# A change to a kernel

A Trainium2 kernel in raw Bass. Each change is traced through the code before it is run; then its result is given, and at the end why.

## The kernel

This version passes the check below.

~~~python
from contextlib import ExitStack
import numpy as np
import concourse.bass as bass
import concourse.mybir as mybir
ALU = mybir.AluOpType
ACT = mybir.ActivationFunctionType
F32 = mybir.dt.float32
F32R = mybir.dt.float32r
F16 = mybir.dt.float16
I32 = mybir.dt.int32
P = 128
TABLES = 26
FIELDS = TABLES + 1
SLOTS = 32
TILES_PER_BLOCK = 4
BLOCK = TILES_PER_BLOCK * P
QUAD = 4
GROUPS = P // QUAD
BATCH = 4
BATCHES = GROUPS // BATCH
COLS = FIELDS - 1
PAIRS = FIELDS * (FIELDS - 1) // 2
CHUNKS = 3
PC = PAIRS // CHUNKS
assert PC * CHUNKS == PAIRS and PC <= P
SELECTED = [7, 12, 13, 22, 23, 24, 25]
NS = len(SELECTED)
SELECTED_ROWS = 1000
CELLS = 8
CP = SELECTED_ROWS // CELLS
LEAD = 4
RING = 8
EARLY = 3
assert NS * CELLS % RING == 0
def in_runs(fields, longest):
    out = []
    for f in fields:
        if out and out[-1][-1] == f - 1 and len(out[-1]) < longest:
            out[-1].append(f)
        else:
            out.append([f])
    return out
LOTS = in_runs([t + 1 for t in range(TABLES) if t not in SELECTED], 4)
SELECTED_RUNS = in_runs([t + 1 for t in SELECTED], NS)
NL = len(LOTS)
FIRST, BETWEEN, LAST = (
    {(0, 0): [("t", 0)], (0, 1): [("t", 1)], (0, 2): [("t", 2)], (0, 3): [("t", 3), ("t", 4)],
     (0, 4): [("t", 5), ("t", 6), ("d", 0)],
     (1, 1): [("p", 0)], (1, 4): [("s", 0)], (2, 2): [("s", 1)], (3, 0): [("s", 2)]},
    {(0, 0): [("u", 3)], (0, 1): [("u", 4)], (0, 2): [("u", 5)], (0, 3): [("u", 6)], (0, 4): [("d", 0)],
     (1, 0): [("r", 0), ("p", 0)], (1, 1): [("r", 1)], (1, 2): [("s", 0)], (1, 4): [("r", 2)],
     (2, 0): [("r", 3)], (2, 2): [("r", 4)], (2, 4): [("s", 1)],
     (3, 0): [("r", 5)], (3, 2): [("r", 6)], (3, 3): [("s", 2)]},
    {(0, 0): [("u", 3)], (0, 1): [("u", 4)], (0, 2): [("u", 5)], (0, 3): [("u", 6)],
     (1, 0): [("r", 0)], (1, 1): [("r", 1)], (1, 2): [("r", 2)], (1, 3): [("r", 3)],
     (1, 4): [("r", 4)], (2, 0): [("r", 5)], (2, 1): [("r", 6)],
     (3, 1): [("h", 0)], (3, 2): [("h", 1)], (3, 3): [("h", 2), ("h", 3)]},
)
def batches_at(work, j, n):
    if j == 0 or work is LAST and j >= 2:
        return list(range(BATCHES)) if n == 0 else []
    return [m for m in range(BATCHES) if m * NL // BATCHES == n]
def run_width(f):
    return COLS if f == 0 else COLS // 2
def pair_loads():
    loads, at = [], 0
    for f in range(FIELDS - 1):
        width, c, row = run_width(f), at // PC, at % PC
        assert row + width <= PC
        if loads and loads[-1][2:4] == [width, c]:
            loads[-1][1] += 1
        else:
            loads.append([f, 1, width, c, row])
        at += width
    assert at == PAIRS
    return loads
LOADS = pair_loads()
def pair_order():
    order = []
    for f in range(FIELDS - 1):
        for cell in range(f * FIELDS, f * FIELDS + run_width(f)):
            a, b = sorted((cell // COLS, cell % COLS + 1))
            order.append(a * (2 * FIELDS - a - 1) // 2 + b - a - 1)
    assert sorted(order) == list(range(PAIRS))
    return order
def dlrm_tower(nc, r_dense_features, ids, tables, W_top1, b_top1, W_top2, b_top2, W_top3, out):
    B = r_dense_features.shape[0]
    N1, N2 = W_top1.shape[1], W_top2.shape[1]
    TILES = B // P
    BLOCKS = TILES // TILES_PER_BLOCK
    C1, C2 = N1 // P, N2 // P
    assert B == BLOCKS * BLOCK and W_top1.shape[0] == 2 * P + PAIRS
    assert all(tables[t].shape[0] == SELECTED_ROWS == CP * CELLS for t in SELECTED)
    ids_v = ids.rearrange("(p t) f -> p t f", p=P)
    x_v = r_dense_features.rearrange("(p t) d -> p (t d)", p=P)
    out_v = out.rearrange("(p t) o -> p (t o)", p=P)
    gram_dram = nc.dram_tensor("gram_dram", [TILES_PER_BLOCK, FIELDS * COLS, P], F32, kind="Internal").ap()
    with ExitStack() as ctx:
        def sb(name, shape, dt=F32):
            return ctx.enter_context(nc.sbuf_tensor(name, shape, dt))
        def pb(name, shape):
            return ctx.enter_context(nc.psum_tensor(name, shape, F32))
        def sem(name):
            return ctx.enter_context(nc.semaphore(name))
        ids_all = sb("ids_all", [P, TILES, TABLES], I32)
        ids_now = sb("ids_now", [P, TILES_PER_BLOCK, TABLES], I32)
        ids_float = sb("ids_float", [P, NS, TILES])
        diagonal = sb("diagonal", [P, 2, TILES_PER_BLOCK, P], F16)
        ones_half = sb("ones_half", [P, P], F16)
        row_int = sb("row_int", [P, CELLS], I32)
        row_of = sb("row_of", [P, CELLS])
        xT = sb("xT", [P, BLOCKS, BLOCK])
        rows = sb("rows", [P, 2, TABLES - NS, P])
        table_hi = sb("table_hi", [P, NS, CELLS, P], F32R)
        table_lo = sb("table_lo", [P, NS, CELLS, P], F32R)
        spread = sb("spread", [P, 2, BLOCK], F16)
        onehot = sb("onehot", [P, RING, BLOCK], F32R)
        chosen = sb("chosen", [P, EARLY + NS, BLOCK])
        eT = sb("eT", [P, 2, GROUPS, QUAD, SLOTS])
        gram = sb("gram", [P, 2, COLS, GROUPS])
        pairs = sb("pairs", [P, CHUNKS, BLOCK])
        w1d = sb("w1d", [P, N1])
        w1p = sb("w1p", [P, CHUNKS, N1])
        w2 = sb("w2", [P, C1, N2])
        w3 = sb("w3", [P, C2])
        b1 = sb("b1", [P, C1])
        b2 = sb("b2", [P, C2])
        h1T = sb("h1T", [P, C1, BLOCK])
        h2T = sb("h2T", [P, C2, BLOCK])
        y_all = sb("y_all", [P, TILES])
        ident = sb("ident", [P, P])
        ident_half = sb("ident_half", [P, P], F16)
        x_rows = chosen[:, :, :].rearrange("p k s -> p (k s)")[:, 0:TILES * P]
        raw = [h2T[:, :, :].rearrange("p c s -> p (c s)"),
               pairs[:, 0:2, :].rearrange("p c s -> p (c s)")]
        w1x = h1T[:, 0:2, :]
        turned = [pb(f"turned{i}", [P, 4, P]) for i in range(2)]
        product = [pb(f"product{i}", [P, 512]) for i in range(2)]
        layer_ps = [pb(f"layer_ps{i}", [P, 512]) for i in range(2)]
        spread_ps = pb("spread_ps", [P, TILES_PER_BLOCK, P])
        chosen_ps = pb("chosen_ps", [P, 512])
        ids_in = sem("ids_in")
        x_in = sem("x_in")
        w_in = sem("w_in")
        raw_in = [sem(f"raw_in{i}") for i in range(2)]
        ident_clear = sem("ident_clear")
        ident_ready = sem("ident_ready")
        row_int_ready = sem("row_int_ready")
        row_of_ready = sem("row_of_ready")
        ident_half_ready = sem("ident_half_ready")
        ids_float_ready = sem("ids_float_ready")
        ones_ready = sem("ones_ready")
        diagonals_made = sem("diagonals_made")
        ids_copied = sem("ids_copied")
        table_hi_ready = sem("table_hi_ready")
        table_lo_ready = sem("table_lo_ready")
        landed = [[sem(f"landed{i}_{n}") for n in range(NL)] for i in range(2)]
        lots_turned = sem("lots_turned")
        pads_clear = sem("pads_clear")
        w1d_ready = sem("w1d_ready")
        xT_filled = [sem("xT_filled_dve"), sem("xT_filled_act")]
        spread_ready = sem("spread_ready")
        spread_out = sem("spread_out")
        onehots_made = sem("onehots_made")
        onehots_used = sem("onehots_used")
        chosen_out = sem("chosen_out")
        eT_filled = [sem("eT_filled_dve"), sem("eT_filled_act")]
        eT_rest = sem("eT_rest")
        products_ready = sem("products_ready")
        products_out = [sem("products_out_dve"), sem("products_out_act")]
        gram_stored = sem("gram_stored")
        pairs_in = [sem(f"pairs_in{t}") for t in range(TILES_PER_BLOCK)]
        layer_ready = sem("layer_ready")
        layer_out = [sem("layer_out_dve"), sem("layer_out_act")]
        out_done = sem("out_done")
        pool_passed = sem("pool_passed")
        sp_passed = sem("sp_passed")
        LOTS_PER_BLOCK = NL * TILES_PER_BLOCK
        BATCHES_PER_BLOCK = BATCHES * TILES_PER_BLOCK
        CELLS_PER_BLOCK = NS * CELLS
        LAYERS = C1 + C2 + 1
        DVE_LAYERS, ACT_LAYERS = (LAYERS + 1) // 2, LAYERS // 2
        WEIGHTS = 7
        assert LOTS_PER_BLOCK % 2 == 0 and C1 % 2 == 0
        row_slot = {f: n for n, f in enumerate(f for lot in LOTS for f in lot)}
        def wait(eng, semaphore, b, per_block, more):
            if isinstance(b, int) and per_block * b + more <= 0:
                return
            eng.wait_ge(semaphore, b * per_block + more)
        def lots_of(j, who):
            return [n for n in range(NL) if (NL * j + n) % 2 == who]
        T = TILES_PER_BLOCK
        WHOLE, HEAD, MIDDLE, TAIL = (0, T), (0, T - 2), (T - 2, T - 1), (T - 1, T)
        LATE_RUNS = ((BLOCKS, MIDDLE), (BLOCKS + 1, TAIL))
        def samples_of(tiles):
            return (tiles[1] - tiles[0]) * P
        def chosen_slot(b, k):
            return 2 * k + b % 2 if k < EARLY else EARLY + k
        def all_blocks(eng, steps):
            steps(0, FIRST)
            with eng.Fori(1, BLOCKS - 1) as b:
                steps(b, BETWEEN)
            steps(BLOCKS - 1, LAST)
        block = ctx.enter_context(nc.Block())
        @block.sync
        def _(sp):
            sp.dma_start(ids_all[:, :, :], ids_v).then_inc(ids_in, 16)
            sp.dma_start(x_rows, x_v).then_inc(x_in, 16)
            for k, t in enumerate(SELECTED):
                if k >= 2:
                    sp.wait_ge(table_hi_ready, k - 1)
                    sp.wait_ge(table_lo_ready, k - 1)
                sp.dma_start(raw[k % 2][0:CP, :], tables[t].rearrange("(p c) d -> p (c d)", p=CP))\
                  .then_inc(raw_in[k % 2], 16)
            sp.dma_start(w1x[:, 0, :], W_top1[0:P, :]).then_inc(w_in, 16)
            sp.dma_start(w1x[:, 1, :], W_top1[P + PAIRS:2 * P + PAIRS, :]).then_inc(w_in, 16)
            sp.dma_start(w1p[0:PC, :, :], W_top1[P:P + PAIRS, :].rearrange("(c p) n -> p c n", p=PC))\
              .then_inc(w_in, 16)
            sp.dma_start(w2[:, :, :], W_top2.rearrange("(c p) n -> p c n", p=P)).then_inc(w_in, 16)
            sp.dma_start(w3[:, :], W_top3.rearrange("(c p) o -> p (c o)", p=P),
                         allow_slow_non_contiguous=True).then_inc(w_in, 16)
            sp.dma_start(b1[:, :], b_top1.rearrange("(c p) -> p c", p=P),
                         allow_slow_non_contiguous=True).then_inc(w_in, 16)
            sp.dma_start(b2[:, :], b_top2.rearrange("(c p) -> p c", p=P),
                         allow_slow_non_contiguous=True).then_inc(w_in, 16)
            def steps(b):
                for t in range(TILES_PER_BLOCK):
                    for who in range(2):
                        wait(sp, products_out[who], b, BATCHES_PER_BLOCK, BATCHES * (t + 1))
                    sp.sem_inc(sp_passed, 1)
                    wait(sp, pairs_in[t], b, 16 * len(LOADS), 0)
                    sp.sem_inc(sp_passed, 1)
                    cells = gram_dram[t].rearrange("(f g) (i q) -> i f g q", g=COLS, i=QUAD)
                    for i in range(QUAD):
                        sp.dma_start(cells[i], gram[SLOTS * i:SLOTS * i + FIELDS, t % 2, :, :])\
                          .then_inc(gram_stored, 16)
                    wait(sp, gram_stored, b, 16 * QUAD * TILES_PER_BLOCK, 16 * QUAD * (t + 1))
                    sp.sem_inc(sp_passed, 1)
                    if t == 1:
                        wait(sp, layer_ready, b, LAYERS, C1 + 1 - LAYERS)
                        sp.sem_inc(sp_passed, 1)
                        bring_back(0)
                    if t >= 1:
                        bring_back(t)
            def bring_back(t):
                cells = gram_dram[t]
                for f0, fields, width, c, row in LOADS:
                    sp.dma_start(pairs[row:row + fields * width, c, t * P:(t + 1) * P],
                                 cells[f0 * FIELDS:f0 * FIELDS + max(width, fields * FIELDS), :]
                                 .rearrange("(f w) s -> f w s", f=fields)[:, 0:width]).then_inc(pairs_in[t], 16)
            steps(0)
            with sp.Fori(1, BLOCKS) as b:
                steps(b)
            sp.wait_ge(layer_out[0], (BLOCKS + 2) * DVE_LAYERS + 1)
            sp.dma_start(out_v, y_all[:, :]).then_inc(out_done, 16)
            sp.wait_ge(out_done, 16)
        @block.gpsimd
        def _(pool):
            nc.gpsimd.memset(ident[:, :], 0.0).then_inc(ident_clear, 1)
            pool.wait_ge(ident_clear, 1)
            nc.gpsimd.affine_select(out=ident[:, :], in_=ident[:, :], compare_op=ALU.not_equal, fill=1.0,
                                    base=0, pattern=[[-1, P]], channel_multiplier=1).then_inc(ident_ready, 1)
            nc.gpsimd.iota(row_int[:, :], pattern=[[1, CELLS]], base=0, channel_multiplier=CELLS)\
              .then_inc(row_int_ready, 1)
            pool.wait_ge(ids_in, 16)
            def steps(b):
                for j in range(TILES_PER_BLOCK):
                    wait(pool, lots_turned, b, LOTS_PER_BLOCK, BLOCKS + NL * (j - 3))
                    nc.gpsimd.tensor_copy(ids_now[:, j, :], ids_all[:, bass.ds(b * TILES_PER_BLOCK + j, 1), :])\
                      .then_inc(ids_copied, 1)
                    for n, lot in enumerate(LOTS):
                        if n == 0:
                            wait(pool, ids_copied, b, TILES_PER_BLOCK, j + 1)
                        wait(pool, lots_turned, b, LOTS_PER_BLOCK, BLOCKS + NL * (j - 2) + n + 1)
                        pool.sem_inc(pool_passed, 1)
                        for f in lot:
                            nc.gpsimd.indirect_dma_start(
                                out=rows[:, j % 2, row_slot[f], :], out_offset=None, in_=tables[f - 1],
                                in_offset=bass.IndirectOffsetOnAxis(ap=ids_now[:, j, f - 1:f], axis=0),
                            ).then_inc(landed[j % 2][n], 16)
            steps(0)
            with pool.Fori(1, BLOCKS) as b:
                steps(b)
        def copy_lot(eng, copy, who, b, j, n):
            if n == lots_of(j, who)[0]:
                wait(eng, products_ready, b, BATCHES_PER_BLOCK, BATCHES * (j - 1))
            f0, k = LOTS[n][0], len(LOTS[n])
            wait(eng, lots_turned, b, LOTS_PER_BLOCK, BLOCKS + NL * j + n + 1)
            copy(eT[:, j % 2, :, :, f0:f0 + k].rearrange("p q i f -> p i q f"),
                 turned[who][:, 0:k, :].rearrange("p f (i q) -> p i q f", i=QUAD)).then_inc(eT_filled[who], 1)
        def copy_products(eng, copy, who, b, j, batches):
            for m in batches:
                if m == 0:
                    wait(eng, gram_stored, b, 16 * QUAD * TILES_PER_BLOCK, 16 * QUAD * (j - 1))
                wait(eng, products_ready, b, BATCHES_PER_BLOCK, j * BATCHES + m + 1)
                for i in (2 * who, 2 * who + 1):
                    part = slice(SLOTS * i, SLOTS * (i + 1))
                    src = product[m % 2][part, 0:BATCH * QUAD * COLS]\
                        .rearrange("p (k i g) -> p k i g", k=BATCH, i=QUAD)[:, :, i, :]
                    dst = gram[part, j % 2, :, m * BATCH:(m + 1) * BATCH].rearrange("p g k -> p k g")
                    last = copy(dst, src)
                last.then_inc(products_out[who], 1)
        def result_of(c, tiles):
            n = samples_of(tiles)
            if c < C1:
                return h1T[:, c, 0:n], b1[:, c:c + 1]
            return h2T[:, c - C1, 0:n], b2[:, c - C1:c - C1 + 1]
        def bank_of(c, who, last_run):
            if last_run and c in (2, 3):
                return turned[who][:, :, :].rearrange("p t s -> p (t s)")
            return layer_ps[who][:, :]
        @block.vector
        def _(dve):
            nc.vector.memset(eT[:, :, :, :, FIELDS:SLOTS].rearrange("p t q i f -> p (t q i) f"), 0.0)\
              .then_inc(pads_clear, 1)
            dve.wait_ge(row_int_ready, 1)
            nc.vector.tensor_copy(row_of[:, :], row_int[:, :]).then_inc(row_of_ready, 1)
            dve.wait_ge(ident_ready, 1)
            nc.vector.tensor_copy(ident_half[:, :], ident[:, :]).then_inc(ident_half_ready, 1)
            dve.wait_ge(ids_in, 16)
            for k, t in enumerate(SELECTED):
                nc.vector.tensor_copy(ids_float[:, k, :], ids_all[:, :, t]).then_inc(ids_float_ready, 1)
            dve.wait_ge(row_of_ready, 1)
            for k in range(0, BLOCKS, 2):
                dve.wait_ge(lots_turned, k + 1)
                nc.vector.tensor_copy(xT[:, k, :], turned[0][:, :, :].rearrange("p t s -> p (t s)"))\
                  .then_inc(xT_filled[0], 1)
            for who in range(2):
                dve.wait_ge(xT_filled[who], BLOCKS // 2)
            def make_onehots(b, k, cells):
                for c in cells:
                    if c == 0:
                        wait(dve, spread_out, b, NS, k + 1)
                    wait(dve, onehots_used, b, CELLS_PER_BLOCK, k * CELLS + c + 1 - RING)
                    nc.vector.tensor_scalar(onehot[:, (k * CELLS + c) % RING, :], spread[:, k % 2, :], row_of[:, c:c + 1], None,
                                            ALU.is_equal).then_inc(onehots_made, 1)
            def select(b, k):
                make_onehots(b, k, range(LEAD, CELLS))
                if k + 1 < NS:
                    make_onehots(b, k + 1, range(LEAD))
            def lower_part(k):
                dve.wait_ge(table_hi_ready, k + 1)
                nc.vector.tensor_tensor(table_lo[0:CP, k, :, :].rearrange("p c d -> p (c d)"), raw[k % 2][0:CP, :],
                                        table_hi[0:CP, k, :, :].rearrange("p c d -> p (c d)").bitcast(F32),
                                        ALU.subtract).then_inc(table_lo_ready, 1)
            def take_in(k):
                make_onehots(0, k, range(LEAD, CELLS))
                if k + 1 < NS:
                    lower_part(k + 1)
                    make_onehots(0, k + 1, range(LEAD))
            nc.vector.memset(ones_half[:, :], 1.0).then_inc(ones_ready, 1)
            lower_part(0)
            make_onehots(0, 0, range(LEAD))
            def fill_rest(b, j):
                wait(dve, products_ready, b, BATCHES_PER_BLOCK, BATCHES * (j - 1))
                if j == 0:
                    wait(dve, chosen_out, b, NS, NS)
                nc.vector.tensor_copy(
                    eT[:, j % 2, :, :, 0].rearrange("p q i -> p i q"),
                    xT[:, bass.ds(b, 1), j * P:(j + 1) * P].rearrange("p o (i q) -> p (o i) q", i=QUAD))
                for k, f in enumerate(f for run in SELECTED_RUNS for f in run):
                    last = nc.vector.tensor_copy(
                        eT[:, j % 2, :, :, f].rearrange("p q i -> p i q"),
                        chosen[:, bass.ds(chosen_slot(b, k), 1), j * P:(j + 1) * P]
                        .rearrange("p o (i q) -> p (o i) q", i=QUAD))
                last.then_inc(eT_rest, 1)
            def steps(b, work):
                for j in range(TILES_PER_BLOCK):
                    for n in range(NL):
                        if n in lots_of(j, 0):
                            copy_lot(dve, nc.vector.tensor_copy, 0, b, j, n)
                        if n == 1 and j > 0:
                            fill_rest(b, j)
                        for kind, c in work.get((j, n), []):
                            if kind == "t":
                                take_in(c)
                            if kind == "u":
                                select(b, c)
                            if kind == "s":
                                select(b + 1, c)
                            if kind == "r" and c % 2 == 0:
                                result(b - 1, c, b - 1, WHOLE)
                            if kind == "h" and c % 2 == 0:
                                result(b, c, b, HEAD)
                        if work is not FIRST or j > 0:
                            copy_products(dve, nc.vector.tensor_copy, 0, b, j - 1, batches_at(work, j, n))
                        if ("p", 0) in work.get((j, n), []):
                            make_onehots(b + 1, 0, range(LEAD))
                    if j == 0:
                        fill_rest(b, j)
                    if work is FIRST and j == 0:
                        dve.wait_ge(w_in, 16 * WEIGHTS)
                        nc.vector.tensor_tensor(w1d[:, :], w1x[:, 0, :], w1x[:, 1, :], ALU.add)\
                          .then_inc(w1d_ready, 1)
            def result(p, c, b, tiles):
                n = samples_of(tiles)
                wait(dve, layer_ready, p, LAYERS, c + 2)
                bank = bank_of(c, 0, tiles is TAIL)
                if c < C1 + C2:
                    dst, bias = result_of(c, tiles)
                    nc.vector.tensor_scalar(dst, bank[:, 0:n], bias, 0.0, ALU.add, ALU.max)\
                      .then_inc(layer_out[0], 1)
                else:
                    nc.vector.tensor_copy(y_all[:, bass.ds(b * TILES_PER_BLOCK + tiles[0], n // P)],
                                          bank[:, 0:n // P]).then_inc(layer_out[0], 1)
            all_blocks(dve, steps)
            copy_products(dve, nc.vector.tensor_copy, 0, BLOCKS - 1, TILES_PER_BLOCK - 1, range(BATCHES))
            for c in range(C1, LAYERS, 2):
                result(BLOCKS - 1, c, BLOCKS - 1, HEAD)
            for p, tiles in LATE_RUNS:
                for c in range(0, LAYERS, 2):
                    result(p, c, BLOCKS - 1, tiles)
        @block.scalar
        def _(act):
            for k in range(1, BLOCKS, 2):
                act.wait_ge(lots_turned, k + 1)
                nc.scalar.copy(xT[:, k, :], turned[1][:, :, :].rearrange("p t s -> p (t s)"))\
                  .then_inc(xT_filled[1], 1)
            def make_diagonal(b, k):
                wait(act, spread_ready, b, NS, k - 1)
                for t in range(TILES_PER_BLOCK):
                    last = nc.scalar.activation(diagonal[:, k % 2, t, :], ident_half[:, :], ACT.Copy,
                                                scale=ids_float[:, k, bass.ds(b * TILES_PER_BLOCK + t, 1)])
                last.then_inc(diagonals_made, 1)
            def copy_spread(b, k):
                wait(act, spread_ready, b, NS, k + 1)
                wait(act, onehots_made, b, CELLS_PER_BLOCK, (k - 1) * CELLS)
                nc.scalar.copy(spread[:, k % 2, :], spread_ps[:, :, :].rearrange("p t s -> p (t s)"))\
                  .then_inc(spread_out, 1)
            def copy_chosen(b, k):
                wait(act, onehots_used, b, CELLS_PER_BLOCK, (k + 1) * CELLS)
                if k in (0, EARLY):
                    wait(act, eT_rest, b, TILES_PER_BLOCK, -TILES_PER_BLOCK if k < EARLY else 0)
                nc.scalar.copy(chosen[:, bass.ds(chosen_slot(b, k), 1), :].rearrange("p o s -> p (o s)"),
                               chosen_ps[:, :]).then_inc(chosen_out, 1)
            def select(b, k):
                if k + 1 < NS:
                    copy_spread(b, k + 1)
                if k + 2 < NS:
                    make_diagonal(b, k + 2)
                copy_chosen(b, k)
            def split(k):
                act.wait_ge(raw_in[k % 2], 16 * (k // 2 + 1))
                nc.scalar.copy(table_hi[0:CP, k, :, :].rearrange("p c d -> p (c d)"), raw[k % 2][0:CP, :])\
                  .then_inc(table_hi_ready, 1)
            act.wait_ge(ident_half_ready, 1)
            act.wait_ge(ids_float_ready, NS)
            make_diagonal(0, 0)
            make_diagonal(0, 1)
            copy_spread(0, 0)
            split(0)
            def result(p, c, b, tiles):
                wait(act, layer_ready, p, LAYERS, c + 2)
                dst, bias = result_of(c, tiles)
                bank = bank_of(c, 1, tiles is TAIL)
                nc.scalar.activation(dst, bank[:, 0:samples_of(tiles)], ACT.Relu, bias=bias)\
                  .then_inc(layer_out[1], 1)
            def steps(b, work):
                for j in range(TILES_PER_BLOCK):
                    for n in range(NL):
                        if n in lots_of(j, 1):
                            copy_lot(act, nc.scalar.copy, 1, b, j, n)
                        for kind, c in work.get((j, n), []):
                            if kind == "t":
                                if c + 1 < NS:
                                    split(c + 1)
                                select(0, c)
                            if kind == "p":
                                copy_spread(b + 1, 0)
                            if kind == "u":
                                select(b, c)
                            if kind == "s":
                                select(b + 1, c)
                            if kind == "r" and c % 2 == 1:
                                result(b - 1, c, b - 1, WHOLE)
                            if kind == "h" and c % 2 == 1:
                                result(b, c, b, HEAD)
                        if work is not FIRST or j > 0:
                            copy_products(act, nc.scalar.copy, 1, b, j - 1, batches_at(work, j, n))
                        if ("d", 0) in work.get((j, n), []):
                            make_diagonal(b + 1, 0)
                            make_diagonal(b + 1, 1)
                if work is FIRST:
                    act.wait_ge(w_in, 16 * WEIGHTS)
            all_blocks(act, steps)
            copy_products(act, nc.scalar.copy, 1, BLOCKS - 1, TILES_PER_BLOCK - 1, range(BATCHES))
            for c in range(C1 + 1, LAYERS, 2):
                result(BLOCKS - 1, c, BLOCKS - 1, HEAD)
            for p, tiles in LATE_RUNS:
                for c in range(1, LAYERS, 2):
                    result(p, c, BLOCKS - 1, tiles)
        @block.tensor
        def _(pe):
            for who in range(2):
                pe.sem_inc(layer_out[who], 1)
            pe.sem_inc(layer_ready, 1)
            pe.wait_ge(ident_ready, 1)
            pe.wait_ge(x_in, 16)
            for k in range(BLOCKS):
                if k >= 2:
                    pe.wait_ge(xT_filled[k % 2], k // 2)
                for t in range(TILES_PER_BLOCK):
                    T = k * TILES_PER_BLOCK + t
                    last = nc.tensor.transpose(turned[k % 2][:, t, :], x_rows[:, T * P:(T + 1) * P], ident[:, :])
                last.then_inc(lots_turned, 1)
            for who in range(2):
                pe.wait_ge(xT_filled[who], BLOCKS // 2)
            def spread_ids(b, k):
                wait(pe, spread_out, b, NS, k)
                wait(pe, diagonals_made, b, NS, k + 1)
                nc.tensor.matmul(spread_ps[:, :, :].rearrange("p t s -> p (t s)"), ones_half[:, :],
                                 diagonal[:, k % 2, :, :].rearrange("p t s -> p (t s)"),
                                 start=True, stop=True).then_inc(spread_ready, 1)
            def select(b, k):
                if k + 1 < NS:
                    spread_ids(b, k + 1)
                wait(pe, chosen_out, b, NS, k)
                for c in range(CELLS):
                    wait(pe, onehots_made, b, CELLS_PER_BLOCK, k * CELLS + c + 1)
                    for part in (table_hi, table_lo):
                        last = nc.tensor.matmul(chosen_ps[:, :], part[0:CP, k, c, :], onehot[0:CP, (k * CELLS + c) % RING, :],
                                                start=(c == 0 and part is table_hi),
                                                stop=(c == CELLS - 1 and part is table_lo))
                    last.then_inc(onehots_used, 1)
            def transpose_lot(b, j, n):
                lot = LOTS[n]
                wait(pe, landed[j % 2][n], b, 32 * len(lot), 16 * len(lot) * (j // 2 + 1))
                who, before = (NL * j + n) % 2, (NL * j + n) // 2
                wait(pe, eT_filled[who], b, LOTS_PER_BLOCK // 2, before)
                for k, f in enumerate(lot):
                    last = nc.tensor.transpose(turned[who][:, k, :], rows[:, j % 2, row_slot[f], :], ident[:, :])
                last.then_inc(lots_turned, 1)
            def multiply(b, j, batches):
                if 0 in batches:
                    for who in range(2):
                        wait(pe, eT_filled[who], b, LOTS_PER_BLOCK // 2,
                             sum(len(lots_of(t, who)) for t in range(j + 1)))
                    wait(pe, eT_rest, b, TILES_PER_BLOCK, j + 1)
                for m in batches:
                    for who in range(2):
                        wait(pe, products_out[who], b, BATCHES_PER_BLOCK, j * BATCHES + m - 1)
                    for k in range(BATCH):
                        q = m * BATCH + k
                        last = nc.tensor.matmul(product[m % 2][:, k * QUAD * COLS:(k + 1) * QUAD * COLS],
                                                eT[:, j % 2, q, :, :].rearrange("p i f -> p (i f)"),
                                                eT[:, j % 2, q, :, 1:FIELDS], start=True, stop=True)
                    last.then_inc(products_ready, 1)
            def pairs_back(b, tiles):
                for t in range(*tiles):
                    wait(pe, pairs_in[t], b, 16 * len(LOADS), 16 * len(LOADS))
            def dense_of(b, tiles):
                return xT[:, bass.ds(b, 1), tiles[0] * P:tiles[1] * P].rearrange("p o s -> p (o s)")
            def pairs_of(k, tiles):
                return pairs[0:PC, k, tiles[0] * P:tiles[1] * P]
            def first_layer_at_once(p, b, tiles):
                n = samples_of(tiles)
                for c in range(C1):
                    if c < 2:
                        wait(pe, layer_out[c], p, (DVE_LAYERS, ACT_LAYERS)[c], 1)
                    nc.tensor.matmul(bank_of(c, c % 2, True)[:, 0:n], w1d[:, c * P:(c + 1) * P],
                                     dense_of(b, tiles), start=True, stop=False)
                pairs_back(b, tiles)
                for c in range(C1):
                    for k in range(CHUNKS):
                        last = nc.tensor.matmul(bank_of(c, c % 2, True)[:, 0:n],
                                                w1p[0:PC, k, c * P:(c + 1) * P],
                                                pairs_of(k, tiles), start=False, stop=(k == CHUNKS - 1))
                    last.then_inc(layer_ready, 1)
            def result(p, c, b, tiles):
                n = samples_of(tiles)
                done = {0: DVE_LAYERS, 1: ACT_LAYERS}
                if c < C1:
                    wait(pe, layer_out[c % 2], p, done[c % 2], c // 2 + 1)
                    units = slice(c * P, (c + 1) * P)
                    nc.tensor.matmul(layer_ps[c % 2][:, 0:n], w1d[:, units], dense_of(b, tiles),
                                     start=True, stop=False)
                    if c == 0:
                        pairs_back(b, tiles)
                    for k in range(CHUNKS):
                        last = nc.tensor.matmul(layer_ps[c % 2][:, 0:n], w1p[0:PC, k, units],
                                                pairs_of(k, tiles), start=False, stop=(k == CHUNKS - 1))
                elif c < C1 + C2:
                    for who in range(2):
                        most = C1 // 2 if who != c % 2 else c // 2
                        wait(pe, layer_out[who], p, done[who], most + 1)
                    for k in range(C1):
                        last = nc.tensor.matmul(layer_ps[c % 2][:, 0:n], w2[:, k, (c - C1) * P:(c - C1 + 1) * P],
                                                h1T[:, k, 0:n], start=(k == 0), stop=(k == C1 - 1))
                else:
                    for who in range(2):
                        wait(pe, layer_out[who], p, done[who], (C1 + C2) // 2 + 1)
                    for t in range(n // P):
                        for k in range(C2):
                            last = nc.tensor.matmul(layer_ps[0][:, t:t + 1], h2T[:, k, t * P:(t + 1) * P],
                                                    w3[:, k:k + 1], start=(k == 0), stop=(k == C2 - 1))
                last.then_inc(layer_ready, 1)
            def take_in(k):
                pe.wait_ge(table_hi_ready, k + 1)
                pe.wait_ge(table_lo_ready, k + 1)
                select(0, k)
            pe.wait_ge(ones_ready, 1)
            pe.wait_ge(pads_clear, 1)
            spread_ids(0, 0)
            def steps(b, work):
                for j in range(TILES_PER_BLOCK):
                    for n in range(NL):
                        transpose_lot(b, j, n)
                        for kind, c in work.get((j, n), []):
                            if kind == "t":
                                take_in(c)
                            if kind == "p":
                                spread_ids(b + 1, 0)
                            if kind == "u":
                                select(b, c)
                            if kind == "s":
                                select(b + 1, c)
                            if kind == "r":
                                result(b - 1, c, b - 1, WHOLE)
                            if kind == "h":
                                result(b, c, b, HEAD)
                        if work is not FIRST or j > 0:
                            multiply(b, j - 1, batches_at(work, j, n))
                if work is FIRST:
                    pe.wait_ge(w_in, 16 * WEIGHTS)
                    pe.wait_ge(w1d_ready, 1)
            all_blocks(pe, steps)
            multiply(BLOCKS - 1, TILES_PER_BLOCK - 1, range(BATCHES))
            for c in range(C1, LAYERS):
                result(BLOCKS - 1, c, BLOCKS - 1, HEAD)
            for c in range(LAYERS):
                result(BLOCKS, c, BLOCKS - 1, MIDDLE)
            first_layer_at_once(BLOCKS + 1, BLOCKS - 1, TAIL)
            for c in range(C1, LAYERS):
                result(BLOCKS + 1, c, BLOCKS - 1, TAIL)
    return nc
def kernel(**inputs):
    import concourse.bacc as bacc
    from concourse.bass_utils import run_bass_kernel_spmd
    names = ["r_dense_features", "ids"] + [f"tbl_{t}" for t in range(TABLES)] + \
            ["W_top1", "b_top1", "W_top2", "b_top2", "W_top3"]
    nc = bacc.Bacc("TRN2", target_bir_lowering=False, num_devices=1)
    arrays, aps = {}, {}
    for name in names:
        a = np.ascontiguousarray(inputs[name])
        if name == "W_top1":
            a = a[np.concatenate([np.arange(P), P + np.array(pair_order()), np.arange(P + PAIRS, a.shape[0])])]
        arrays[f"in_{name}"] = a
        aps[name] = nc.dram_tensor(f"in_{name}", a.shape, mybir.dt.from_np(a.dtype), kind="ExternalInput").ap()
    out = nc.dram_tensor("out_y", [inputs["ids"].shape[0], 1], F32, kind="ExternalOutput").ap()
    dlrm_tower(nc, aps["r_dense_features"], aps["ids"], [aps[f"tbl_{t}"] for t in range(TABLES)],
               aps["W_top1"], aps["b_top1"], aps["W_top2"], aps["b_top2"], aps["W_top3"], out)
    return run_bass_kernel_spmd(nc, [arrays], core_ids=[0]).results[0]["out_y"]
~~~

## The check

Each version is built for the chip and then run in the instruction-level simulator with its race detector on. The run must end, and the outputs must be finite and agree with the reference within bounds. A version can fail by a data race, a semaphore race, a deadlock, NaN or inf, wrong values, a read of memory that it has not written, or a refusal by the build. The simulator fills memory that was never written with NaN and refuses most reads of bytes that still belong to an earlier tile.

## Change 1, to the kernel above

~~~diff
--- before.py
+++ after.py
@@ -11,7 +11,6 @@
 P = 128
 TABLES = 26
 FIELDS = TABLES + 1
-SLOTS = 32
 TILES_PER_BLOCK = 4
 BLOCK = TILES_PER_BLOCK * P
 QUAD = 4
@@ -23,6 +22,9 @@
 CHUNKS = 3
 PC = PAIRS // CHUNKS
 assert PC * CHUNKS == PAIRS and PC <= P
+AROUND = ((0, slice(0, FIELDS)), (1, slice(0, 2 * FIELDS)), (2, slice(0, 3 * FIELDS)), (0, slice(64, 4 * FIELDS)))
+LAYERS_OF_GRAM = 3
+assert 64 <= 3 * FIELDS and 4 * FIELDS <= P
 SELECTED = [7, 12, 13, 22, 23, 24, 25]
 NS = len(SELECTED)
 SELECTED_ROWS = 1000
@@ -116,8 +118,8 @@
         spread = sb("spread", [P, 2, BLOCK], F16)
         onehot = sb("onehot", [P, RING, BLOCK], F32R)
         chosen = sb("chosen", [P, EARLY + NS, BLOCK])
-        eT = sb("eT", [P, 2, GROUPS, QUAD, SLOTS])
-        gram = sb("gram", [P, 2, COLS, GROUPS])
+        eT = sb("eT", [P, 2, GROUPS, QUAD, FIELDS])
+        gram = sb("gram", [P, 2, LAYERS_OF_GRAM, COLS, GROUPS])
         pairs = sb("pairs", [P, CHUNKS, BLOCK])
         w1d = sb("w1d", [P, N1])
         w1p = sb("w1p", [P, CHUNKS, N1])
@@ -156,7 +158,6 @@
         table_lo_ready = sem("table_lo_ready")
         landed = [[sem(f"landed{i}_{n}") for n in range(NL)] for i in range(2)]
         lots_turned = sem("lots_turned")
-        pads_clear = sem("pads_clear")
         w1d_ready = sem("w1d_ready")
         xT_filled = [sem("xT_filled_dve"), sem("xT_filled_act")]
         spread_ready = sem("spread_ready")
@@ -232,7 +233,7 @@
                     sp.sem_inc(sp_passed, 1)
                     cells = gram_dram[t].rearrange("(f g) (i q) -> i f g q", g=COLS, i=QUAD)
                     for i in range(QUAD):
-                        sp.dma_start(cells[i], gram[SLOTS * i:SLOTS * i + FIELDS, t % 2, :, :])\
+                        sp.dma_start(cells[i], gram[FIELDS * i:FIELDS * (i + 1), t % 2, AROUND[i][0], :, :])\
                           .then_inc(gram_stored, 16)
                     wait(sp, gram_stored, b, 16 * QUAD * TILES_PER_BLOCK, 16 * QUAD * (t + 1))
                     sp.sem_inc(sp_passed, 1)
@@ -294,10 +295,10 @@
                     wait(eng, gram_stored, b, 16 * QUAD * TILES_PER_BLOCK, 16 * QUAD * (j - 1))
                 wait(eng, products_ready, b, BATCHES_PER_BLOCK, j * BATCHES + m + 1)
                 for i in (2 * who, 2 * who + 1):
-                    part = slice(SLOTS * i, SLOTS * (i + 1))
+                    layer, part = AROUND[i]
                     src = product[m % 2][part, 0:BATCH * QUAD * COLS]\
                         .rearrange("p (k i g) -> p k i g", k=BATCH, i=QUAD)[:, :, i, :]
-                    dst = gram[part, j % 2, :, m * BATCH:(m + 1) * BATCH].rearrange("p g k -> p k g")
+                    dst = gram[part, j % 2, layer, :, m * BATCH:(m + 1) * BATCH].rearrange("p g k -> p k g")
                     last = copy(dst, src)
                 last.then_inc(products_out[who], 1)
         def result_of(c, tiles):
@@ -311,8 +312,6 @@
             return layer_ps[who][:, :]
         @block.vector
         def _(dve):
-            nc.vector.memset(eT[:, :, :, :, FIELDS:SLOTS].rearrange("p t q i f -> p (t q i) f"), 0.0)\
-              .then_inc(pads_clear, 1)
             dve.wait_ge(row_int_ready, 1)
             nc.vector.tensor_copy(row_of[:, :], row_int[:, :]).then_inc(row_of_ready, 1)
             dve.wait_ge(ident_ready, 1)
@@ -541,7 +540,7 @@
                         wait(pe, products_out[who], b, BATCHES_PER_BLOCK, j * BATCHES + m - 1)
                     for k in range(BATCH):
                         q = m * BATCH + k
-                        last = nc.tensor.matmul(product[m % 2][:, k * QUAD * COLS:(k + 1) * QUAD * COLS],
+                        last = nc.tensor.matmul(product[m % 2][0:QUAD * FIELDS, k * QUAD * COLS:(k + 1) * QUAD * COLS],
                                                 eT[:, j % 2, q, :, :].rearrange("p i f -> p (i f)"),
                                                 eT[:, j % 2, q, :, 1:FIELDS], start=True, stop=True)
                     last.then_inc(products_ready, 1)
@@ -599,7 +598,6 @@
                 pe.wait_ge(table_lo_ready, k + 1)
                 select(0, k)
             pe.wait_ge(ones_ready, 1)
-            pe.wait_ge(pads_clear, 1)
             spread_ids(0, 0)
             def steps(b, work):
                 for j in range(TILES_PER_BLOCK):
~~~

### Trace

1. The hunks, in order.
- `SLOTS` is removed.
- `AROUND` and `LAYERS_OF_GRAM = 3` are added: sample i maps to (layer, partitions) = (0, 0:27), (1, 0:54), (2, 0:81), (0, 64:108).
- `eT` shrinks to 27 slots a sample; `gram` gains an axis of 3 layers.
- Semaphore `pads_clear` is removed.
- The store DMA reads `gram[27i:27(i+1), t % 2, AROUND[i][0]]`.
- `copy_products` reads `product[m % 2][part]` and writes `gram[part, j % 2, layer]` with the new ranges.
- The DVE memset of the `eT` pads is removed.
- The product matmul writes partitions `0:108`.
- The PE wait on `pads_clear` is removed.

2. Space. `eT` before: 2·32·4·32·4 = 32768 bytes a partition; after: 2·32·4·27·4 = 27648, less by 5120. `gram` before: 2·26·32·4 = 6656; after: 19968, more by 13312. Net growth is 8192 bytes. The total depends on B, N1 and N2, which are not printed, so it cannot be formed. Of the fixed parts, `table_hi` and `table_lo` take 28672 each, `chosen` 20480, `rows` 19456, `onehot` 16384. PSUM shapes are unchanged at eight banks.

3. Is every byte of `eT` that the matmul reads written, now that the memset is gone? The stationary operand is `eT[:, j % 2, q, :, :]`, fields 0..26. `copy_lot` writes the fields of `LOTS`: 1-4, 5-7, 9-12, 15-18, 19-22, so NL = 5. `fill_rest` writes field 0 and 8, 13, 14, 23-26. Together these are 0..26 with no gap. `multiply` waits on `eT_filled[who]` and on `eT_rest` at `j + 1` before batch 0. The removed block took only `pads_clear` with it, and that semaphore guarded only slots 27..31, which no longer exist. The DVE stream now opens with `dve.wait_ge(row_int_ready, 1)`, which needs nothing from the memset.

4. The matmul. `lhsT` is [128, 4·27 = 108] contiguous fp32; `rhs` is [128, 4, 26], 104 columns; the output is partitions 0..107, columns 104k..104k+103, at most 416 of 512. M = 108 matches the output and starts at partition 0. Each matmul has `start=True, stop=True`, so nothing accumulates. Output row 27i + f holds field f of sample i; column block i holds fields 1..26 of sample i. The wanted blocks are rows 0-26, 27-53, 54-80, 81-107 against column blocks 0..3.

5. Values through `gram`. Copy i takes column block i over `part` into layer `AROUND[i][0]`; the DMA takes rows 27i..27i+26 of that layer.
- i = 0: written 0:27 in layer 0, read 0:27.
- i = 1: written 0:54 in layer 1, read 27:54.
- i = 2: written 0:81 in layer 2, read 54:81.
- i = 3: written 64:108 in layer 0, read 81:108.

Layer 0 is shared by 0:27 and 64:108, which are disjoint. All rows read from PSUM lie below 108 and were written by the matmul. All rows read by the DMA were written once m has run 0..7. The values reaching `gram_dram` equal the old ones. The copies start at partition 0 or 64; the DMA starts at 27, 54 and 81, a plain dim-0 range of 27 partitions, as wide as before.

6. `gram` ordering. SP waits `products_out[who]` at `BATCHES * (t + 1)` for both engines, 8 for t = 0 and 32 for t = 3 of block 0. The copiers wait `gram_stored` at `16 * QUAD * (j - 1)`: for j = 2 that is 64, the full count of tile 0's four DMAs, and SP issues tile 1's stores only after it has seen 64 itself. These waits are per tile half and cover all three layers. SBUF is in order here.

7. Who reads `product[m % 2]`, and where? `for i in (2 * who, 2 * who + 1)` gives DVE i = 0, 1 and ACT i = 2, 3. One `product` tensor is [128, 512] fp32, one 2 KiB bank.
- Before: DVE read partitions 0:32 and 32:64, quadrants 0 and 1; ACT read 64:96 and 96:128, quadrants 2 and 3. The two engines never met in a quadrant.
- After: DVE reads 0:27 (quadrant 0) and 0:54 (quadrants 0, 1). ACT reads 0:81 (quadrants 0, 1, 2) and 64:108 (quadrants 2, 3).

ACT's copy for i = 2 now shares quadrants 0 and 1 of the bank with both DVE copies. The columns differ: blocks 0 and 1 for DVE, block 2 for ACT.

8. Do different columns, or the fact that both only read, make this safe? The Trainium skill, "PSUM — Partial Sum Buffer", states that two engines on one bank and quadrant at once raise `PSUM_COLLISION`, a ScalarE read against a VectorE read included, on the same bytes or on disjoint columns; only different quadrants or banks run clean. So the pair needs an order.

9. Is there a wait that orders DVE's copies of batch m against ACT's? `copy_products` has two waits: `gram_stored` when m == 0 and `products_ready` at `j * BATCHES + m + 1`. Both engines wait on the same values, and neither waits on the other's `products_out`.
- First trip: b = 0, `FIRST`, j = 1, tile 0. `batches_at` gives n = 0 → m 0, 1; n = 1 → 2, 3; n = 2 → 4; n = 3 → 5, 6; n = 4 → 7. For m = 0 the `gram_stored` wait is skipped (−64 ≤ 0) and both wait `products_ready ≥ 1`. Before that, ACT has done `copy_lot` for lot (5 + 0) % 2 = 1, which PE itself waits past only through `lots_turned`; nothing there involves DVE's later copy.
- m = 1: both wait `products_ready ≥ 2`. PE issued batch 1 after `products_out[who] ≥ 0`, skipped. Bank `product[1]`, same overlap.
- m = 2: PE waits `products_out[who] ≥ 1` for both. That orders both m = 0 reads before the rewrite of `product[0]`, not against each other.
- Middle trips at j = 0 and the tail calls with `range(BATCHES)` run eight batches in a row, both engines released by the same increment each time.

No line orders the two readers. The pair is unordered on every schedule, for every batch, and one increment starts both.

10. Remaining places. PE against the readers keeps its order: `products_ready` sits on the last matmul of the batch, and matmuls complete in program order; the `products_out` wait of step 9 guards the rewrite. The increments on `products_out` stay one per batch per engine, so no count changes and no wait becomes unreachable. The two copies of one engine write different layers or disjoint partitions of `gram`. The copy over 64:108 spans 44 partitions from a quadrant start; the Trainium skill does not say that such a span is refused.

11. Weighing. Values, initialisation and semaphore counts hold. The fault shown by the printed lines is the one in steps 7 to 9: DVE and ACT read quadrants 0 and 1 of one `product` bank with nothing between them, first at tile 0, batch 0 of block 0. An earlier refusal for space is possible with 8192 more bytes a partition but cannot be shown. The forecast is a PSUM bank conflict reported as a data race, with a pass as the second outcome should two reads of disjoint bytes go unreported.

Verdict before the run: it fails with a data race (chance of passing: 27 in 100).

### Result

The version failed with a data race.

~~~text
PsumBankConflict: PSUM bank conflict (core 0): Activation READ(product0) and the earlier DVE READ(product0) both use PSUM bank 2, partitions 0-31, and nothing orders them: the earlier instruction is DVE instruction #89 and engine Activation is only synchronized with DVE instructions through #86.
Prior Instruction I-1044 : DVE TensorCopy out=[dt.float32@gram_set+832:[[4992, 54], [1, 4], [32, 26]]] in=[dt.float32@product0_set+26:[[512, 54], [104, 4], [1, 26]]]  update:S[products_out_dve]++1
Current Instruction I-2244 : ACT TensorCopy wait:S[products_ready]>=1 out=[dt.float32@gram_set+1664:[[4992, 81], [1, 4], [32, 26]]] in=[dt.float32@product0_set+52:[[512, 81], [104, 4], [1, 26]]] 
~~~

## Trying a fix

Steps 7 to 9 found this fault. The message names ACT's 81-partition read of `product0` at column 52 (i = 2) and DVE's 54-partition read at 26 (i = 1), meeting in partitions 0-31. Splitting sample 2 at partition 64 separates the readers by quadrant, without a wait.

~~~diff
--- before.py
+++ after.py
@@ -23,5 +23,7 @@
 PC = PAIRS // CHUNKS
 assert PC * CHUNKS == PAIRS and PC <= P
-AROUND = ((0, slice(0, FIELDS)), (1, slice(0, 2 * FIELDS)), (2, slice(0, 3 * FIELDS)), (0, slice(64, 4 * FIELDS)))
+AROUND = (0, 1, 2, 0)
+SHARES = (((0, slice(0, FIELDS)), (1, slice(0, 2 * FIELDS)), (2, slice(0, 64))),
+          ((2, slice(64, 3 * FIELDS)), (3, slice(64, 4 * FIELDS))))
 LAYERS_OF_GRAM = 3
 assert 64 <= 3 * FIELDS and 4 * FIELDS <= P
@@ -234,5 +236,5 @@
                     cells = gram_dram[t].rearrange("(f g) (i q) -> i f g q", g=COLS, i=QUAD)
                     for i in range(QUAD):
-                        sp.dma_start(cells[i], gram[FIELDS * i:FIELDS * (i + 1), t % 2, AROUND[i][0], :, :])\
+                        sp.dma_start(cells[i], gram[FIELDS * i:FIELDS * (i + 1), t % 2, AROUND[i], :, :])\
                           .then_inc(gram_stored, 16)
                     wait(sp, gram_stored, b, 16 * QUAD * TILES_PER_BLOCK, 16 * QUAD * (t + 1))
@@ -295,6 +297,6 @@
                     wait(eng, gram_stored, b, 16 * QUAD * TILES_PER_BLOCK, 16 * QUAD * (j - 1))
                 wait(eng, products_ready, b, BATCHES_PER_BLOCK, j * BATCHES + m + 1)
-                for i in (2 * who, 2 * who + 1):
-                    layer, part = AROUND[i]
+                for i, part in SHARES[who]:
+                    layer = AROUND[i]
                     src = product[m % 2][part, 0:BATCH * QUAD * COLS]\
                         .rearrange("p (k i g) -> p k i g", k=BATCH, i=QUAD)[:, :, i, :]
~~~

DVE now reads and writes only partitions below 64, ACT only 64 to 107, so they share no quadrant of a `product` bank. Layer 2 gets rows 54-63 from DVE and 64-80 from ACT; the store waits for both `products_out` counts, which stay one per batch. No tensor grows. DVE's third copy adds work but no dependency. The remaining risk is a second fault hidden behind the first, such as a wrong value from the new layout; none shows. Chance of passing: 91 in 100.

The patched version passed the check.

The pass confirms that splitting DVE and ACT at partition 64 clears the conflict, and that the values stay within bounds; the patched version was not run on a chip. It cures the fault and adds no wait. The 27-slot `eT` and the three-layer `gram` stay. It gives up the four-copy split: five copies a batch, three of them on DVE. No other printed place needs the same repair.

## Why change 1 failed

The rule is in the Trainium skill, "PSUM — Partial Sum Buffer": two engines may not access one bank and quadrant at once, read against read and disjoint columns included. Before the change, `slice(SLOTS * i, SLOTS * (i + 1))` kept DVE in partitions 0-63 and ACT in 64-127. A chip would meet the fault where the reads overlap in time: `PSUM_COLLISION`, status 1004, mostly wrong data read (not run).

The trace in hindsight. Steps 7 to 9 decided it. One clause of step 9 is false: PE never waits on `lots_turned`, which its own transposes increment; `copy_lot` waits on it, and PE waits on `eT_filled`. The conclusion of step 9 does not rest on that clause. The runs settle three doubts: the build did not refuse the 8192 extra bytes a partition, which step 2 could not total because B, N1 and N2 are not printed; reads of disjoint columns are reported; and the copy over 64:108 of step 10, kept in the patched version, ran there without a refusal.

To carry over. When a change moves the partitions or the bank that an engine reads or writes in PSUM, list bank and 32-partition quadrants for each engine. Where two engines share a bank and quadrant, their accesses need an order, direct or through a third engine, or a split that gives each engine its own quadrants or its own bank, even for reads of disjoint columns.
